# A change to a kernel

A Trainium2 kernel in raw Bass. Each change is traced through the code before it is run; then its result is given, and at the end why.

## The inputs

From the reference program:

~~~python
kernel_name = 'mk_xattn_seq_d2_seqx_r8_9a1179'
~~~

The reference program's inputs, by name, type and shape:

~~~text
x: float32 [4, 256, 256]
ctx_1024: float32 [4, 1601, 128]
mask_BxS2_bk0: bool [4, 1601]
L0_xattn_ln_q_g: float32 [256]
L0_xattn_ln_q_b: float32 [256]
L0_xattn_Wq: float32 [256, 1024]
L0_xattn_Wkv: float32 [128, 2048]
L0_xattn_Wo: float32 [1024, 256]
L0_xattn_attn_gate: float32 [1]
L0_xattn_ln_ff_g: float32 [256]
L0_xattn_ln_ff_b: float32 [256]
L0_xattn_W1: float32 [256, 1024]
L0_xattn_W2: float32 [1024, 256]
L0_xattn_ff_gate: float32 [1]
L1_xattn_W_mem: float32 [256, 128]
L1_xattn_W_gate: float32 [256, 512]
L1_xattn_b_gate: float32 [256]
L1_xattn_norm_w: float32 [256]
~~~

## The kernel

This version passes the check below. Parts that the changes do not touch are left out, as marked.

~~~python
import concourse.bass as bass
from concourse import mybir
from contextlib import ExitStack
import math
F32 = mybir.dt.float32
F32R = mybir.dt.float32r
U8 = mybir.dt.uint8
ACT = mybir.ActivationFunctionType
ALU = mybir.AluOpType
AX = mybir.AxisListType
P = 128
BIG = 2.0 ** 100
RECIPROCAL_PARTS = 4
PAIRS = 8
# ... lines 15 to 23 stand in the diff
               ("D", 7): "z.2 g.1.0 h.1.1 g.1.1", ("F", 7): "d.2 e.1.0 e.1.1"}
def items(words):
    return [(w[0],) + tuple(int(n) for n in w.split(".")[1:]) for w in words.split()]
def row_phase(j):
    out = [("M", j + 1, 0), ("S", j, 0), ("M", j + 1, 1)]
    for g in range(1, KEY_GROUPS):
        out += [("M", j + 1, g + 1), ("S", j, g)]
    return out
def full_phase(j):
# ... lines 33 to 35 left out
    for c in range(4):
        out += [("K", j + 2, c), ("L", j + 2, c), ("E", j - 1, c)]
        if c < len(units):
# ... lines 39 to 45 stand in the diff
    ahead = [i for i in body if i[1] >= AHEAD[i[0]] and i[0] != "a"]
    early = items("""X.1 B.1 T.1.0 c.1.0 T.1.1 c.1.1 T.1.2 c.1.2 T.1.3 c.1.3 Z.1 T.1.4 c.1.4 W.1 J.1 C.1 Y.1.0 Y.1.1 P.1.0 Y.1.2 P.1.1 Y.1.3 P.1.2 P.1.3 G.4
                     K.8.0 K.8.1 Q.4 L.8.0 M.8.0 M.8.1 I.1.0 K.8.2 L.8.1 M.8.2 M.8.3 K.8.3 V.4.0 I.1.1 L.8.2 M.8.4 M.8.5 V.4.1
# ... lines 49 to 53 left out
def cross_attention_kernel(nc, x, media, media_mask, ln_q_g, ln_q_b, Wq, Wkv, Wo, attn_gate,
                           ln_ff_g, ln_ff_b, W1, W2, ff_gate, W_mem, W_gate, b_gate, norm_w, out):
    BATCH, TOK, DIM = x.shape
    KEYS, MED = media.shape[1:]
    INNER = Wq.shape[1]
    FF = W1.shape[1]
    HD = 64
    QT = TOK // P
    DT = DIM // P
    FT = FF // P
    KT = -(-KEYS // P)
    TAIL = KEYS - (KT - 1) * P
    GROUPS = -(-KT // 2)
    KPAD = KEYS + KEYS % 2
    assert QT == 2 and DT == 2 and MED == P and TOK == 256 and KT % 2 == 1
    CHUNKS = [(0, 402), (402, 802), (802, 1202), (1202, KPAD)]
    NCH = len(CHUNKS)
# ... lines 71 to 78 left out
    ABANKS = 4
    BODY = body_order()
    FIRST = first_order(BODY)
    LAST = [k for i in BODY if i[1] < AHEAD[i[0]] for k in [i] + items(LAST_EXTRAS.get(i, ""))]
    assert sorted(FIRST) == sorted(i for i in BODY if i[1] >= AHEAD[i[0]] and i[0] != "a")
    USES_BANK = "TWGKVRAOM"
    def side_banks(order):
        table, n = {}, 0
        for item in order:
            if item[0] == "M":
                n += n % 2
            if item == ("G", PAIRS - 2):
# ... lines 91 to 97 stand in the diff
    FIRST_BANKS = dict(zip(items("""T.1.0 T.1.1 T.1.2 T.1.3 T.1.4 W.1 G.4 K.8.0 K.8.1 K.8.2 K.8.3 V.4.0 V.4.1 V.4.2 V.4.3
                                    K.9.0 K.9.1 K.9.2 R.8 K.9.3 V.4.4 V.4.5 V.4.6 G.5"""),
                           (0, 1, 2, 3, 0, 1, 2, 3, 0, 1, 2, 3, 0, 1, 3, 0, 1, 2, 3, 0, 0, 2, 1, 3)))
    def bank_of(order, item):
        own = FIRST_BANKS if order is FIRST else LAST_BANKS if order is LAST else BANK
        return own.get(item, BANK[item])
# ... lines 104 to 111 left out
        for item in order:
# ... lines 113 to 126 left out
    LANES = 2
    assert BATCH % LANES == 0
    with ExitStack() as ctx:
# ... lines 130 to 133 left out
        def ph(name, shape, dt=F32):
            starts[name] = used[0]
            used[0] += (mybir.dt.size(dt) * math.prod(shape[1:]) + 31) // 32 * 32
            return phase.enter_context(nc.sbuf_tensor(name, shape, dt))
# ... lines 138 to 143 left out
        gates = sb("gates", [P, 2])
        xs = sb("xs", [P, BATCH, QT, DIM])
# ... lines 146 to 149 left out
        nat0 = sb("nat0", [P, KT, MED])
        wk_hi, wk_lo = ph("wk_hi", [P, INNER], F32R), ph("wk_lo", [P, INNER], F32R)
        wv_hi, wv_lo = ph("wv_hi", [P, INNER], F32R), ph("wv_lo", [P, INNER], F32R)
# ... lines 153 to 159 stand in the diff
        inv8 = ph("inv8", [P, KEYS], U8)
        msum = ph("msum", [P, 6])
        part = ph("part", [P, TUNITS])
# ... lines 163 to 168 left out
        ring = ph("ring", [P, GROUPS, 2, 2, TOK])
        raw_kv = ring[:, 0:2, :, :, :].rearrange("p g h i q -> p (g h i q)")
        acc = ph("acc", [P, 2, 2, TOK])
# ... lines 172 to 182 stand in the diff
                if offset:
                    spot.enter_context(nc.sbuf_tensor(f"below_{name}", [P, offset], U8))
                return spot.enter_context(nc.sbuf_tensor(name, shape, dt))
        def spread(offset, name, shape, n, dt=F32):
# ... lines 187 to 192 stand in the diff
        MT_AT = 16 * KB + 2 * MT_SIZE
        assert starts["mt"] == MT_AT
        w2, w2_lo = at(0, "w2", [P, FT, DIM]), at(0, "w2_lo", [P, FT, DIM], F32R)
# ... lines 196 to 200 left out
        w1, w1_lo = at(MT_AT, "w1", [P, DT, FF]), at(MT_AT, "w1_lo", [P, DT, FF], F32R)
        w1_hi = at(MT_AT + 8 * KB, "w1_hi", [P, DT, FF], F32R)
        normw = at(MT_AT + 16 * KB, "normw", [P, DIM])
# ... lines 204 to 210 stand in the diff
        zts_lo = [at(spot, f"t_zt_lo{i}", [P, DT, TOK], F32R) for i, spot in enumerate(ZT_AT)]
        zts_hi = spread(DEAD_V, "t_zt_hi", [P, DT, TOK], 3, F32R) + [at(DEAD_K + 36 * KB, "t_zt_hi3", [P, DT, TOK], F32R)]
        wg = at(DEAD_V + 6 * KB, "wg", [P, 2 * DT, DIM])
# ... lines 214 to 217 left out
        mts_lo = spread(DEAD_RING + LANES * MT_SIZE, "t_mt_lo", [MED, KPAD], LANES, F32R)
        free = DEAD_RING + 2 * LANES * MT_SIZE
        gms_hi, gms_lo = spread(free, "t_gm_hi", [MED, TOK], LANES, F32R), spread(free + 2 * KB, "t_gm_lo", [MED, TOK], LANES, F32R)
# ... lines 221 to 229 stand in the diff
        ctx.enter_context(phase)
        psum = ctx.enter_context(nc.psum_tensor("psum", [P, 4096], F32))
        score_set = [psum[:, 1024 * i:1024 * (i + 1)] for i in range(2)]
        aux = [psum[:, 512 * i:512 * (i + 1)] for i in range(4, 8)]
# ... lines 234 to 240 stand in the diff
        ff2_psum = [aux[2], aux[3], aux[2], aux[3]]
        x2t_bank = [aux[0], aux[0], lane_bank[0][0], lane_bank[1][0]]
        gm_bank = [aux[1], aux[1], lane_bank[0][0], lane_bank[1][0]]
        PIECES = [(0, 1024), (1024, 1536), (1536, KEYS)]
        MEDIA_AT = [(0, 1024, 1536), (512, 512, 0)]
        NEAR_TILES = 8
        HALVES = ((0, NEAR_TILES * P), (NEAR_TILES * P, KEYS))
        PT_ORDER = [(lane, u) for groups in (range(4), range(4, GROUPS)) for lane in range(LANES) for u in groups]
# ... lines 249 to 264 stand in the diff
        S = {n: sem("s_" + n) for n in NAMES}
        S.update({(n, lane): sem(f"s_{n}_{lane}") for n in LANE_NAMES for lane in range(LANES)})
        S.update({(n, part): sem(f"s_{n}_{part}") for n in ("wk_in", "wv_in", "wq_in") for part in range(2)})
        TAIL_STEPS = 3 * LANES
        ROUNDS = BATCH // LANES
        def need(eng, name, it, per, k):
            if it * per + k > 0:
                eng.wait_ge(S[name], it * per + k)
        def upto(eng, name, b, k):
            if b * PER[name] + k > 0:
                eng.wait_ge(S[name], b * PER[name] + k)
        def emptied(eng, b, item):
# ... lines 277 to 287 left out
            elif kind == "A":
                upto(eng, "od_in", b, n + 1)
            elif kind == "W":
                upto(eng, "zt_in", b, n + 1)
# ... lines 292 to 298 stand in the diff
            return mm
        def hidden_psum(i, half):
            return first_hidden if (i, half) == (0, 0) else score_set[0] if half else score_set[1]
        def rows_of(t):
            return P if t < KT - 1 else TAIL
        def turned(u):
            return u * TURN * P, min((u + 1) * TURN * P, KEYS)
# ... lines 306 to 312 stand in the diff
            wq_v = Wq.rearrange("(t p) n -> p t n", p=P)
            for part, w in enumerate((slice(0, NEAR), slice(NEAR, INNER))):
                sp.dma_start(raw_kv[:, w], Wkv[:, w]).then_inc(S["wk_in", part], 16)
                sp.dma_start(wq[:, :, w], wq_v[:, :, w]).then_inc(S["wq_in", part], 16)
                sp.dma_start(raw_kv[:, INNER:2 * INNER][:, w], Wkv[:, INNER:2 * INNER][:, w]).then_inc(S["wv_in", part], 16)
# ... lines 318 to 324 stand in the diff
            ):
                sp.dma_start(dst, src).then_inc(S["weights_in"], 16)
            for b in range(BATCH - 1):
# ... lines 328 to 333 stand in the diff
            upto(sp, "k_full", BATCH - 1, PAIRS * NCH)
            upto(sp, "v_full", BATCH - 1, PAIRS // 2 * GROUPS)
            for dst, src in (
# ... lines 337 to 339 left out
            ):
                sp.dma_start(dst, src).then_inc(S["gate_weights_in"], 16)
            sp.dma_start(w2[:, :, :], W2.rearrange("(t p) n -> p t n", p=P)).then_inc(S["w2_in"], 16)
            sp.dma_start(normw[:, :], norm_w.rearrange("(a n) -> a n", a=1).broadcast_to([P, DIM]))\
                .then_inc(S["late_weights_in"], 16)
# ... lines 345 to 350 left out
            for i in range(BATCH):
                if i == LANES:
                    upto(sp, "ad_full", BATCH - 1, PAIRS)
                sp.dma_start(nats[i][:, 0:KT - 1, :], media_full[i, :, :, :]).then_inc(S[f"media_in{i // LANES}", i % LANES], 16)
                sp.dma_start(nats[i][0:TAIL, KT - 1, :], media_tail[i, :, :]).then_inc(S[f"media_in{i // LANES}", i % LANES], 16)
            for it in range(ROUNDS):
                store(it)
            for lane in range(LANES):
                sp.wait_ge(S["out_stored", lane], 16 * QT * ROUNDS)
        @block.gpsimd
        def _(pool):
# ... lines 362 to 373 left out
            def split_ff_weights(n, pieces):
                raw, hi, lo, landed = ((w1, w1_hi, w1_lo, "w1_in"), (w2, w2_hi, w2_lo, "w2_in"))[n]
                pool.wait_ge(S[landed], 16)
                for i in pieces:
                    at_once = [t.rearrange("p a n -> p (a n)")[:, 512 * i:512 * (i + 1)] for t in (hi, raw, lo)]
                    nc.gpsimd.tensor_copy(at_once[0], at_once[1]).then_inc(S["ff_w_hi"], 1)
                    pool.wait_ge(S["ff_w_hi"], 4 * n + i + 1)
# ... lines 381 to 386 stand in the diff
                    raw, hi, lo = [t.rearrange("p a n -> p (a n)")[:, 512 * n:512 * (n + 1)] for t in (wq, wq_hi, wq_lo)]
                    nc.gpsimd.tensor_copy(hi, raw).then_inc(S["wq_hi"], 1)
                    pool.wait_ge(S["wq_hi"], n + 1)
                    nc.gpsimd.tensor_tensor(lo, raw, hi.bitcast(F32), ALU.subtract).then_inc(S["wq_split"], 1)
            def next_media_lo(b):
                upto(pool, "mt_mixed", b, 2 * NCH)
                for c, (c0, c1) in enumerate(REAL_CHUNKS):
                    upto(pool, "mt_hi", b, NCH + c + 1)
                    nc.gpsimd.tensor_tensor(mt_lo[:, c0:c1], mt[:, c0:c1], mt_hi[:, c0:c1].bitcast(F32), ALU.subtract)\
                        .then_inc(S["mt_lo"], 1)
            def sums(b, next_batch):
                for j in range(PAIRS):
# ... lines 399 to 402 left out
                        .then_inc(S["acc_done"], 1)
                    for g in range(2, GROUPS - 1):
                        upto(pool, "p_ready", b, n0 + g + 1)
# ... lines 406 to 411 stand in the diff
                    if next_batch and j == 5:
                        next_media_lo(b)
                    if next_batch and j == 3:
                        upto(pool, "var_ready", b, 2)
                        reciprocal_root(0, "rstd_ready")
                    if not next_batch and j == 3:
                        pool.wait_ge(S["ff_var"], BATCH - 1)
                        nc.gpsimd.tensor_tensor(rstd[:, 0:BATCH - 1, :], var[:, 0:BATCH - 1, :], mhalf[:, 0:BATCH - 1, :],
                                                ALU.pow).then_inc(S["ff_rstd"], 1)
# ... lines 421 to 425 left out
            for n, w in enumerate((slice(0, NEAR), slice(NEAR, INNER))):
                if n:
                    pool.wait_ge(S["mt_lo"], NCH)
                for i, (name, lo, hi) in enumerate((("wk_in", wk_lo, wk_hi), ("wv_in", wv_lo, wv_hi))):
                    raw = raw_kv[:, i * INNER:(i + 1) * INNER]
                    pool.wait_ge(S[name, n], 16)
                    nc.gpsimd.tensor_copy(hi[:, w], raw[:, w]).then_inc(S["kv_hi"], 1)
                    pool.wait_ge(S["kv_hi"], 2 * n + i + 1)
                    nc.gpsimd.tensor_tensor(lo[:, w], raw[:, w], hi[:, w].bitcast(F32), ALU.subtract)\
                        .then_inc(S["kv_split"], 1)
            sums(0, True)
# ... lines 437 to 442 stand in the diff
                for lane in range(LANES):
                    for t in range(QT):
                        rms_root(it, lane, t)
        @block.scalar
        def _(act):
            def turned_in(i):
                act.wait_ge(S["ff_turned"], i + 1)
# ... lines 450 to 452 left out
                last.then_inc(S["ff_zfull"], 1)
            def gelu(i, half):
                act.wait_ge(S["ff_hidden"], 2 * i + half + 1)
                if half == 0 and i >= LANES:
                    act.wait_ge(S["ff_out"], i - LANES + 1)
                nc.scalar.activation(gts[i % LANES][:, 4 * half:4 * half + 4, :],
                                     hidden_psum(i, half).rearrange("p (c q) -> p c q", c=4), ACT.Gelu)\
                    .then_inc(S["ff_gelu"], 1)
            def x2_turned(i):
                act.wait_ge(S["x2t_psum"], i + 1)
                nc.scalar.copy(zts[i][:, :, :], x2t_bank[i].rearrange("p (t q) -> p t q", t=DT))\
                    .then_inc(S["x2t_ready"], 1)
            def memory_hi(i):
                act.wait_ge(S["gm_psum"], i + 1)
                nc.scalar.activation(gms_hi[i % LANES][:, :], gm_bank[i][:, 0:TOK], ACT.Copy, scale=L1_SCALE)\
                    .then_inc(S["gm_hi_ready"], 1)
# ... lines 469 to 473 left out
            def softmax(it, lane, t):
                need(act, ("l1_max", lane), it, QT, t + 1)
                for (c0, c1), den in ((HALVES[0], l1den0), (HALVES[1], l1den1)):
                    nc.scalar.activation(p1s[lane][:, t, c0:c1], lane_psum[lane][:, c0:c1], ACT.Exp,
                                         bias=l1max[lane][:, t:t + 1],
                                         accum_out=den[lane][:, t:t + 1]).then_inc(S["l1_exp", lane], 1)
# ... lines 480 to 489 left out
            def u_in(it, lane, tiles=(0, 1)):
                c0, c1 = tiles[0] * P, (tiles[-1] + 1) * P
                need(act, ("u_psum", lane), it, QT, tiles[-1] + 1)
                nc.scalar.copy(uts[lane][:, c0:c1], lane_bank[lane][3][:, c0:c1]).then_inc(S["u_ready", lane], len(tiles))
            def finish(it, lane, tiles=range(QT)):
                for t in tiles:
                    need(act, ("fused_ready", lane), it, QT, t + 1)
                    nc.scalar.activation(squares[lane][:, t, :], fuseds[lane][:, t, :], ACT.Square,
                                         accum_out=l1sum[lane][:, t:t + 1]).then_inc(S["square_ready", lane], 1)
            def media_hi(it, lane, piece):
                c0, c1 = PIECES[piece]
                at0 = MEDIA_AT[it][piece]
                need(act, ("media_t_psum", lane), it, len(PIECES), piece + 1)
                nc.scalar.copy(mts_hi[lane][:, c0:c1], lane_psum[lane][:, at0:at0 + c1 - c0]).then_inc(S["media_hi", lane], 1)
            act.dma_start(xs[:, 0, :, :], x_v[0, :, :, :]).then_inc(S["x0_in"], 16)
# ... lines 505 to 510 stand in the diff
                    nc.scalar.copy(norms[:, :, :], score_set[0][:, 0:4 * DT].rearrange("p (a t) -> p a t", a=4))\
                        .then_inc(S["norms_ready"], 1)
                    act.wait_ge(S["norms_ready"], 1)
                for item in order:
                    kind, n = item[0], item[1]
# ... lines 516 to 526 stand in the diff
                        upto(act, "mt_mixed", b, NCH * n + item[2] + 1)
                        nc.scalar.copy(mt_hi[:, c0:c1], mt[:, c0:c1]).then_inc(S["mt_hi"], 1)
                    elif kind == "c":
                        c0, c1 = turned(item[2])
                        upto(act, "mt_in", b, n * TUNITS + item[2] + 1)
                        nc.scalar.activation(mt[:, c0:c1], mt[:, c0:c1], ACT.Copy,
                                             accum_out=part[:, item[2]:item[2] + 1]).then_inc(S["part_in"], 1)
# ... lines 534 to 545 left out
                    elif kind == "a":
                        upto(act, "zt_in", b, n + 1)
                        nc.scalar.copy(zt_hi[:, :, :], zt[:, :, :]).then_inc(S["zt_hi"], 1)
                    elif kind == "G":
# ... lines 550 to 552 left out
                        nc.scalar.activation(q_hi[:, m:m + 2, :], bank.rearrange("p (a q) -> p a q", a=2),
                                             ACT.Copy, scale=qs[:, 0:1]).then_inc(S["q_hi"], 1)
                    elif kind == "K":
                        c0, c1 = CHUNKS[item[2]]
                        upto(act, "k_full", b, n * NCH + item[2] + 1)
                        nc.scalar.copy(k_hi[:, n % 2, c0:c1], bank[:, 0:c1 - c0]).then_inc(S["k_hi"], 1)
                    elif kind == "V":
                        u = item[2]
                        upto(act, "v_full", b, n * GROUPS + u + 1)
                        r = rows_of(2 * u)
                        w = 2 if 2 * u + 1 < KT else 1
# ... lines 564 to 575 stand in the diff
                        m = n * GROUPS + g
                        upto(act, "s_full", b, 2 * (m + 1))
                        if order is FIRST and item == ("S", PAIRS, 0):
# ... lines 579 to 589 left out
                    elif kind == "w":
                        act.wait_ge(S["wg_psum"], 1)
                        nc.scalar.copy(wg[:, :, :], gate_psum.rearrange("p (f n) -> p f n", f=2 * DT))\
                            .then_inc(S["wg_ready"], 1)
# ... lines 594 to 596 left out
            act.wait_ge(S["weights_in"], 16 * 3)
            nc.scalar.activation(gates[:, :], gates[:, :], ACT.Tanh).then_inc(S["gates_ready"], 1)
# ... lines 599 to 646 left out
        def _(dve):
# ... lines 648 to 653 left out
            nc.vector.memset(mt_lo[:, KEYS:KPAD].bitcast(F32), 0.0).then_inc(S["consts"], 1)
            dve.wait_ge(S["identity"], 3)
            nc.vector.tensor_copy(identr[:, :], ident[:, :]).then_inc(S["consts"], 1)
            dve.wait_ge(S["x0_in"], 16)
            def tail_step(instruction):
                steps[1] += 1
                instruction.then_inc(S["tail_step"], 1)
                dve.wait_ge(S["tail_step"], steps[1])
            def statistics(i):
# ... lines 663 to 669 left out
                nc.vector.tensor_scalar(var[:, i, :], mv[:, i, :, 1], LN_EPS, None, ALU.add).then_inc(S["ff_var"], 1)
# ... lines 671 to 705 left out
            def maximum(it, lane, t):
# ... lines 707 to 710 left out
                nc.vector.tensor_scalar(l1max[lane][:, t:t + 1], l1top[lane][:, 0:1], l1top[lane][:, 1:2], -1.0,
                                        ALU.max, ALU.mult).then_inc(S["l1_max", lane], 1)
# ... lines 713 to 720 left out
            def context(it, lane, tiles=range(QT)):
                need(dve, ("gx_ready", lane), it, 1, 1)
                for t in tiles:
                    need(dve, ("ctx_psum", lane), it, QT, t + 1)
                    bank = lane_bank[lane][2 + t]
# ... lines 726 to 735 left out
            def gate_of_tokens(it, lane):
                if it == 0 and lane == 0:
                    dve.wait_ge(S["gate_weights_in"], 16 * 3)
# ... lines 739 to 751 left out
            def mean_square(it, lane, tiles=range(QT)):
                for t in tiles:
                    need(dve, ("square_ready", lane), it, QT, t + 1)
                    nc.vector.tensor_scalar(var[:, lane, t:t + 1], l1sum[lane][:, t:t + 1], 1.0 / DIM, RMS_EPS,
                                            ALU.mult, ALU.add).then_inc(S["ssq_ready", lane], 1)
            def result(it, lane, tiles=range(QT)):
                need(dve, ("out_stored", lane), it, 16 * QT, 0)
                for t in tiles:
                    need(dve, ("rms_ready", lane), it, QT, t + 1)
                    nc.vector.scalar_tensor_tensor(ress[lane][:, t, :], fuseds[lane][:, t, :],
                                                   rstd[:, lane, t:t + 1], normw[:, :],
                                                   ALU.mult, ALU.mult).then_inc(S["out_ready", lane], 1)
            def attention(b, order):
# ... lines 765 to 769 left out
                for item in order:
                    kind, n = item[0], item[1]
                    if kind in USES_BANK:
                        bank = aux[bank_of(order, item)]
                    if kind == "X":
# ... lines 775 to 781 left out
                        nc.vector.tensor_scalar(var[:, 0, :], mv[:, 0, :, 1], LN_EPS, None, ALU.add)\
                            .then_inc(S["var_ready"], 1)
                    elif kind == "Z":
# ... lines 785 to 789 left out
                        last.then_inc(S["z_ready"], 1)
                    elif kind == "B":
                        upto(dve, "mask_summed", b, n + 1)
                        nc.vector.tensor_scalar(msum[:, 1:2], msum[:, 0:1], 0.5, None, ALU.is_le)
                        step(nc.vector.tensor_scalar(msum[:, 2:3], msum[:, 0:1], 1.0, None, ALU.max))
                        nc.vector.tensor_scalar(qs[:, :], msum[:, 1:2], -Q_SCALE, Q_SCALE, ALU.mult, ALU.add)\
# ... lines 796 to 807 stand in the diff
                        step(nc.vector.reduce_sum(msum[:, 4:5], part[:, :], axis=AX.X))
                        upto(dve, "inv_ready", b, n + 1)
                        step(nc.vector.tensor_scalar(msum[:, 5:6], msum[:, 4:5], msum[:, 3:4], None, ALU.mult))
                    elif kind == "Y":
                        c0, c1 = REAL_CHUNKS[item[2]]
                        nc.vector.scalar_tensor_tensor(mt[:, c0:c1], inv8[:, c0:c1], msum[:, 5:6], mt[:, c0:c1],
                                                       ALU.mult, ALU.add).then_inc(S["mt_mixed"], 1)
                    elif kind == "P" and order is FIRST:
                        c0, c1 = REAL_CHUNKS[item[2]]
                        upto(dve, "mt_hi", b, NCH * n + item[2] + 1)
                        nc.vector.tensor_tensor(mt_lo[:, c0:c1], mt[:, c0:c1], mt_hi[:, c0:c1].bitcast(F32),
                                                ALU.subtract).then_inc(S["mt_lo"], 1)
# ... lines 820 to 823 left out
                    elif kind == "Q":
                        upto(dve, "q_hi", b, n + 1)
                        bank = aux[bank_of(order, ("G", n))]
                        m = 2 * n % PAIRS
                        nc.vector.scalar_tensor_tensor(q_lo[:, m:m + 2, :], bank.rearrange("p (a q) -> p a q", a=2),
                                                       qs[:, 0:1], q_hi[:, m:m + 2, :].bitcast(F32),
                                                       ALU.mult, ALU.subtract).then_inc(S["q_lo"], 1)
# ... lines 831 to 836 left out
                    elif kind == "M":
# ... lines 838 to 844 left out
                        nc.vector.tensor_reduce(mx[:, t, :, c], pair[:, :, 0:min(c1, KEYS) - c0],
                                                axis=AX.X, op=ALU.max).then_inc(S["m_max"], 1)
                    elif kind == "N":
# ... lines 848 to 853 left out
                        nc.vector.tensor_scalar(negl[:, :, :, 0:HD // 2],
                                                m4[:, :, :].unsqueeze(3).broadcast_to([P, QT, 2, HD // 2]),
                                                -1.0, None, ALU.mult).then_inc(S["negl_ready"], 1)
                    elif kind == "U":
# ... lines 858 to 862 left out
                        nc.vector.tensor_tensor(acc[0:TAIL, :, 0, :], acc[0:TAIL, :, 0, :],
                                                ring[0:TAIL, GROUPS - 1, :, 0, :], ALU.add).then_inc(S["acc_ready"], 1)
                    elif kind == "E":
# ... lines 866 to 888 stand in the diff
                    elif kind == "d":
                        split_tokens(n)
                    elif kind == "e":
# ... lines 892 to 903 stand in the diff
                nc.vector.memset(mts_lo[lane][:, KEYS:KPAD].bitcast(F32), 0.0).then_inc(S["pad_ready", lane], 1)
            normalised(BATCH - 1)
            ff_sum(0)
            split_gelu(2, 0)
            dve.wait_ge(S["wctx_psum"], 1)
            nc.vector.tensor_copy(wctx[:, :], wctx_psum).then_inc(S["wctx_ready"], 1)
# ... lines 910 to 922 left out
            for it in range(ROUNDS):
# ... lines 924 to 944 left out
                else:
                    dve.wait_ge(S["late_weights_in"], 16)
# ... lines 947 to 969 left out
        def _(pe):
            mm = nc.tensor.matmul
# ... lines 972 to 979 left out
            def turn_z(i):
                pe.wait_ge(S["ff_z"], i + 1)
# ... lines 982 to 985 left out
                else:
                    pe.wait_ge(S["ff_gelu"], 1)
                transpose_tokens(turn_psum[i], zs[i]).then_inc(S["ff_turned"], 1)
            def turn_gate_weights():
                upto(pe, "p_ready", BATCH - 1, (PAIRS - 1) * GROUPS)
                pe.wait_ge(S["gate_weights_in"], 16 * 3)
# ... lines 992 to 995 left out
                last.then_inc(S["wg_psum"], 1)
            def hidden(i, half):
                pe.wait_ge(S["ff_zt"], i + 1)
                if (i, half) == (0, 0):
                    pe.wait_ge(S["ff_w_split"], 4)
# ... lines 1001 to 1004 left out
                else:
                    pe.wait_ge(S["ff_gelu"], 2 * (i - 1) + half + 1)
# ... lines 1007 to 1009 left out
                    last = split_mm(dst[:, (f % 4) * TOK:(f % 4 + 1) * TOK],
                                    [(w[:, t, c], z_t[i][:, t, :]) for t in range(DT)
                                     for w, z_t in ((w1_hi, zts_hi), (w1_lo, zts_hi), (w1_hi, zts_lo))])
# ... lines 1013 to 1019 stand in the diff
                hi, lo = gts_hi[i % LANES], gts_lo[i % LANES]
                for t in range(QT):
                    q = slice(t * P, (t + 1) * P)
                    for f in range(FT):
                        if t == 0 and f % 4 == 0:
                            pe.wait_ge(S["ff_gsplit"], 2 * i + f // 4 + 1)
# ... lines 1026 to 1028 left out
                last.then_inc(S["ff_out"], 1)
            def turn_x2(i):
                pe.wait_ge(S["x2_ready"], i + 1)
                if i == 0:
                    pe.wait_ge(S["wctx_ready"], 1)
                elif i == 1:
                    pe.wait_ge(S["x2t_ready"], 1)
                transpose_tokens(x2t_bank[i], xs[:, i, :, :]).then_inc(S["x2t_psum"], 1)
            def turned_memory(i):
                pe.wait_ge(S["x2t_ready"], i + 1)
                if i == 0:
                    pe.wait_ge(S["ff_zfull"], BATCH)
                elif i == 1:
                    pe.wait_ge(S["gm_lo_ready"], 1)
                for t in range(DT):
                    last = mm(gm_bank[i][:, 0:TOK], wm[:, t, :], zts[i][:, t, :], start=(t == 0), stop=(t == DT - 1))
                last.then_inc(S["gm_psum"], 1)
# ... lines 1046 to 1055 left out
            def scores(it, lane, t):
                if t == 0:
                    pe.wait_ge(S["gm_lo_ready"], it * LANES + lane + 1)
                    pe.wait_ge(S["pad_ready", lane], 1)
                q = slice(t * P, (t + 1) * P)
                hi, lo = mts_hi[lane], mts_lo[lane]
# ... lines 1062 to 1097 left out
            def combine_weights():
                pe.wait_ge(S["wg_ready"], 1)
                pe.wait_ge(S["ff_zfull"], 3)
# ... lines 1101 to 1104 left out
                last.then_inc(S["wctx_psum"], 1)
# ... lines 1106 to 1117 left out
            def attention(b, order):
# ... lines 1119 to 1123 left out
                for item in order:
                    kind, n = item[0], item[1]
                    if kind in USES_BANK:
                        bank = aux[bank_of(order, item)]
# ... lines 1128 to 1206 left out
                    elif kind == "S":
# ... lines 1208 to 1215 left out
                        if order is LAST and n == PAIRS - 1 and g < 2:
                            pe.wait_ge(*((S["wg_ready"], 1) if g else (S["ff_zfull"], 2)))
# ... lines 1218 to 1245 left out
                    elif kind == "D":
                        upto(pe, "acc_ready", b, n + 1)
                        bank = aux[bank_of(order, ("A", n))]
                        for h in range(2):
                            last = mm(bank[h * HD:(h + 1) * HD, TOK:2 * TOK], ones[:, 0:HD],
# ... lines 1251 to 1263 stand in the diff
                    elif kind == "w":
                        turn_gate_weights()
                    elif kind == "h":
                        hidden(n, item[2])
            attention(-1, FIRST)
            pe.wait_ge(S["weights_in"], 16 * 3)
# ... lines 1270 to 1285 left out
            pe.wait_ge(S["ff_gelu"], 2 * BATCH)
            turn_media(0, 0, 0, KT)
            pe.wait_ge(S["x2t_ready"], 2)
            pe.wait_ge(S["gm_lo_ready"], 2)
            turn_media(0, 1, 0, 8)
            ff_out(3)
            pe.wait_ge(S["x2_ready"], 3)
            turn_media(0, 1, 8, KT - 1)
            for it in range(ROUNDS):
                scores(it, 0, 0)
                if it == 0:
                    pe.wait_ge(S["x2_ready"], BATCH)
# ... lines 1298 to 1305 left out
                if it < ROUNDS - 1:
# ... lines 1307 to 1318 left out
                    pe.wait_ge(S["gm_lo_ready"], LANES * (it + 1) + 1)
# ... lines 1320 to 1322 left out
                    pe.wait_ge(S["gm_lo_ready"], LANES * (it + 1) + 2)
# ... lines 1324 to 1356 left out
~~~

## The check

Each version is built for the chip and then run in the instruction-level simulator with its race detector on. The run must end, and the outputs must be finite and agree with the reference within bounds. A version can fail by a data race, a semaphore race, a deadlock, NaN or inf, wrong values, a read of memory that it has not written, or a refusal by the build. The simulator fills memory that was never written with NaN and refuses most reads of bytes that still belong to an earlier tile.

## Change 1, to the kernel above

~~~diff
--- before.py
+++ after.py
@@ -15,9 +15,9 @@
 KEY_GROUPS = 7
 SCORE_STEPS = 8
 AHEAD = {"S": PAIRS, "M": PAIRS, "N": PAIRS, "R": PAIRS, "K": PAIRS, "L": PAIRS, "U": PAIRS, "A": PAIRS, "D": PAIRS, "E": PAIRS,
-         "F": PAIRS, "V": PAIRS // 2, "G": PAIRS // 2, "O": 1, "H": 1, "T": 1, "a": 1, "c": 1, "B": 1, "C": 1, "Y": 1, "P": 1, "X": 1, "Z": 1,
+         "F": PAIRS, "V": PAIRS // 2, "G": PAIRS // 2, "O": 1, "H": 1, "f": PAIRS, "T": 1, "a": 1, "c": 1, "B": 1, "C": 1, "Y": 1, "P": 1, "X": 1, "Z": 1,
          "W": 1, "I": 1, "J": 1, "Q": PAIRS // 2}
-FULL_EXTRAS = {2: "G.3 Q.3", 3: "T.1.0 T.1.1 T.1.2", 4: "T.1.3 T.1.4", 5: "W.1", 6: "G.4 Q.4", 7: "G.5 Q.5", 9: "O.0 H.0 G.6 Q.6"}
+FULL_EXTRAS = {2: "G.3 Q.3", 3: "T.1.0 T.1.1 T.1.2", 4: "T.1.3 T.1.4", 5: "O.0.0 H.0.0 W.1", 6: "G.4 Q.4", 7: "G.5 Q.5", 9: "O.0.1 H.0.1 G.6 Q.6"}
 COLUMN_EXTRAS = {2: "B.1 J.1", 3: "c.1.0 c.1.1 c.1.2 X.1", 4: "c.1.3 c.1.4 Z.1 C.1 Y.1.0 Y.1.1", 5: "a.1 Y.1.2 Y.1.3 P.1.0 P.1.1 P.1.2 P.1.3", 7: "I.1.0 I.1.1"}
 LAST_EXTRAS = {("A", 2): "s.0 s.1", ("A", 3): "s.2", ("A", 4): "n.0 n.1", ("A", 5): "n.2", ("F", 5): "z.0 z.1",
                ("U", 6): "d.0 d.1", ("A", 6): "w.0", ("S", 7, 6): "h.0.0 h.0.1 g.0.0 g.0.1", ("A", 7): "h.1.0 e.0.0 e.0.1",
@@ -39,7 +39,7 @@
             out.append(("V", n, units[c]))
     return out + [("F", j - 1), ("R", j + 1)]
 def column_phase(j):
-    return [("U", j)] + items(COLUMN_EXTRAS.get(j, "")) + [("A", j), ("D", j)]
+    return [("U", j), ("f", j - 1)] + items(COLUMN_EXTRAS.get(j, "")) + [("A", j), ("D", j)]
 def body_order():
     return [i for j in range(2, PAIRS + 2) for i in row_phase(j) + full_phase(j) + column_phase(j)]
 def first_order(body):
@@ -91,7 +91,7 @@
                 n += 2
             if item[0] in USES_BANK:
                 table[item] = n % ABANKS
-                n += 2 if item[0] == "M" else 1
+                n += 2 if item[0] == "M" else ABANKS if item == ("O", 0, 0) else 1
         return table
     BANK = side_banks(BODY)
     LAST_BANKS = side_banks(LAST[:LAST.index(("R", PAIRS - 1))])
@@ -153,7 +153,7 @@
         mt_hi, mt_lo = ph("mt_hi", [MED, KPAD], F32R), ph("mt_lo", [MED, KPAD], F32R)
         mt = ph("mt", [MED, KEYS])
         wq, wq_hi = ph("wq", [P, DT, INNER]), ph("wq_hi", [P, DT, INNER], F32R)
-        mask8 = ph("mask8", [P, BATCH, KEYS], U8)
+        mask8 = ph("mask8", [P, KEYS], U8)
         k_hi, k_lo = ph("k_hi", [P, 2, KPAD], F32R), ph("k_lo", [P, 2, KPAD], F32R)
         q_hi, q_lo = ph("q_hi", [P, PAIRS, TOK], F32R), ph("q_lo", [P, PAIRS, TOK], F32R)
         maskrow = ph("maskrow", [P, KPAD], F32R)
@@ -172,11 +172,11 @@
         mx = ph("mx", [P, QT, 2, NCH])
         m4 = ph("m4", [P, QT, 2])
         negl = ph("negl", [P, QT, 2, HD], F32R)
-        nm = ph("nm", [P, TOK], F32R)
         od = ph("od", [P, 2 * TOK])
-        rec = ph("rec", [P, TOK])
-        wo = ph("wo", [P, PAIRS, DIM])
-        ot = ph("ot", [P, PAIRS, TOK])
+        rec = ring[:, GROUPS - 1, 0, 1, :]
+        wo, wo_hi = ph("wo", [P, PAIRS, DIM]), ph("wo_hi", [P, PAIRS, DIM], F32R)
+        HALF = PAIRS // 2
+        ot_hi, ot_lo = ph("ot_hi", [P, HALF, TOK], F32R), ph("ot_lo", [P, HALF, TOK], F32R)
         phase.close()
         def at(offset, name, shape, dt=F32):
             with ExitStack() as spot:
@@ -187,6 +187,8 @@
             size = (4 * math.prod(shape[1:]) + 31) // 32 * 32
             return [at(offset + i * size, f"{name}{i}", shape, dt) for i in range(n)]
         KB = 1024
+        nm = at(starts["ring"] + 4 * ((GROUPS - 1) * 4 + 3) * TOK, "nm", [P, TOK], F32R)
+        wo_lo = at(starts["wo"], "wo_lo", [P, PAIRS, DIM], F32R)
         wq_lo = at(starts["wq"], "wq_lo", [P, DT, INNER], F32R)
         zt_hi, zt_lo = at(starts["z"], "zt_hi", [P, DT, TOK], F32R), at(starts["zt"], "zt_lo", [P, DT, TOK], F32R)
         MT_SIZE = 4 * KPAD + 24
@@ -204,7 +206,7 @@
         wctx = at(MT_AT + 17 * KB, "wctx", [MED, 2 * DIM])
         DEAD_Z, DEAD_V, DEAD_K, DEAD_RING = [starts[t] for t in ("z", "v", "k_hi", "ring")]
         DEAD_WQ = MT_AT + 19 * KB
-        zs = spread(DEAD_Z, "t_z", [P, QT, DIM], 2) + [at(DEAD_WQ + 4 * KB, "t_z2", [P, QT, DIM])]
+        zs = spread(DEAD_Z, "t_z", [P, QT, DIM], 2) + [at(DEAD_K + 28 * KB, "t_z2", [P, QT, DIM])]
         zs.append(at(DEAD_K + 32 * KB, "t_z3", [P, QT, DIM]))
         ZT_AT = [DEAD_WQ, DEAD_WQ + 2 * KB, DEAD_V + 10 * KB, DEAD_K + 34 * KB]
         zts = [at(spot, f"t_zt{i}", [P, DT, TOK]) for i, spot in enumerate(ZT_AT)]
@@ -221,9 +223,9 @@
         cxs, gxs, gate_s, fuseds, squares, ress = (
             spread(free + 4 * KB * (i + 1), name, [P, QT, DIM], LANES)
             for i, name in enumerate(("t_cx", "t_gx", "t_gate", "t_fused", "t_square", "t_res")))
-        uts = spread(DEAD_WQ + 6 * KB, "t_u", [MED, TOK], LANES)
+        uts = spread(DEAD_Z, "t_u", [MED, TOK], LANES)
         l1top, l1max, l1den0, l1den1, l1rec, l1sum = (
-            spread(DEAD_WQ + 8 * KB + 64 * i, name, [P, QT], LANES)
+            spread(DEAD_Z + 2 * KB + 64 * i, name, [P, QT], LANES)
             for i, name in enumerate(("t_top", "t_max", "t_den", "t_den_far", "t_rec", "t_sum")))
         p1s = [at(0, "t_p10", [P, QT, KPAD]), at(MT_AT, "t_p11", [P, QT, KPAD])]
         pts = spread(DEAD_K, "t_pt", [P, KT, TOK], LANES)
@@ -234,7 +236,7 @@
         aux_pair = [psum[:, 1024 * i:1024 * (i + 1)].rearrange("p (h n) -> p h n", h=2) for i in (2, 3)]
         lane_psum = [psum[:, 2048 * lane:2048 * (lane + 1)] for lane in range(LANES)]
         lane_bank = [[lane_psum[lane][:, 512 * i:512 * (i + 1)] for i in range(4)] for lane in range(LANES)]
-        assert BANK["A", 6] == 0 and BANK["A", 7] == BANK["R", 7] == 3 and BANK["O", 0] == 2
+        assert BANK["A", 6] == 0 and BANK["A", 7] == BANK["R", 7] == 3 and BANK["O", 0, 1] == 2
         turn_psum = [score_set[1][:, 0:512], score_set[1][:, 512:1024], aux[0], aux[1]]
         gate_psum, wctx_psum = score_set[0], aux[0]
         first_hidden = psum[:, 2560:3584]
@@ -249,16 +251,16 @@
         PER = {"media_in": 32,
                "t_full": TUNITS, "w_full": 1, "g_full": PAIRS // 2, "k_full": NCH * PAIRS, "v_full": GROUPS * PAIRS // 2,
                "m_full": 2 * SCORE_STEPS * PAIRS, "r_full": PAIRS, "s_full": 2 * GROUPS * PAIRS, "ad_full": PAIRS,
-               "o_full": 1,
+               "o_full": 2, "ot_made": PAIRS, "ot_hi": PAIRS,
                "zt_hi": 1, "zt_lo": 1, "k_hi": NCH * PAIRS, "v_in": GROUPS * PAIRS // 2, "q_hi": PAIRS // 2, "zt_in": 1, "nm_in": PAIRS,
                "p_ready": GROUPS * PAIRS, "od_in": PAIRS, "mt_hi": NCH, "part_in": TUNITS,
                "k_lo": NCH * PAIRS, "m_max": SCORE_STEPS * PAIRS, "m4_ready": PAIRS, "negl_ready": PAIRS,
                "q_lo": PAIRS // 2, "mt_in": TUNITS, "rec_ready": RECIPROCAL_PARTS * PAIRS, "ot_ready": PAIRS,
-               "x1_ready": 1, "mt_mixed": NCH, "mt_lo": NCH, "inv_ready": 1, "qs_ready": 1, "var_ready": 1, "z_ready": 1,
+               "x1_ready": 2, "mt_mixed": NCH, "mt_lo": NCH, "inv_ready": 1, "qs_ready": 1, "var_ready": 1, "z_ready": 1,
                "maskrow_ready": 2, "attention_step": 6, "mask_summed": 1,
                "acc_done": (GROUPS - 2) * PAIRS, "acc_folded": PAIRS, "acc_ready": PAIRS, "rstd_ready": 1}
         NAMES = list(PER) + """norms_in norms_psum norms_ready weights_in consts identity kv_hi kv_split
-            wq_hi wq_split w1_in w2_in ff_w_hi ff_w_split ff_zfull ff_gsplit gates_ready gate_weights_in wg_psum wg_ready wctx_psum wctx_ready late_weights_in ff_var ff_rstd ff_z ff_turned ff_zt ff_hidden ff_gelu ff_out x2_ready x2t_psum x2t_ready gm_psum gm_hi_ready gm_lo_ready x0_in x_in mask0_in media0_in tail_step""".split()
+            wo_hi wo_split mask_in wq_hi wq_split w1_in w2_in ff_w_hi ff_w_split ff_zfull ff_gsplit gates_ready gate_weights_in wg_psum wg_ready wctx_psum wctx_ready late_weights_in ff_var ff_rstd ff_z ff_turned ff_zt ff_hidden ff_gelu ff_out x2_ready x2t_psum x2t_ready gm_psum gm_hi_ready gm_lo_ready x0_in x_in mask0_in media0_in tail_step""".split()
         LANE_NAMES = """cx_ready media_in1 media_in0 media_t_psum media_hi media_lo pad_ready
             l1_scores l1_max l1_exp pt_psum pt_act pt_dve u_psum u_ready gx_psum gx_ready ctx_psum ctx_ready
             gate_ready fused_ready square_ready ssq_ready rms_ready out_ready out_stored""".split()
@@ -292,7 +294,7 @@
             elif kind == "G":
                 upto(eng, "q_lo", b, n + 1)
             elif kind == "O":
-                upto(eng, "x1_ready", b, n + 1)
+                upto(eng, "x1_ready", b, 2 * n + item[2] + 1)
         def split_mm(dst, parts):
             for n, (a, m) in enumerate(parts):
                 mm = nc.tensor.matmul(dst, a, m, start=(n == 0), stop=(n == len(parts) - 1))
@@ -306,7 +308,7 @@
         block = ctx.enter_context(nc.Block())
         @block.sync
         def _(sp):
-            sp.dma_start(mask8[:, 0, :], media_mask[0:1, :].broadcast_to([P, KEYS])).then_inc(S["mask0_in"], 16)
+            sp.dma_start(mask8[:, :], media_mask[0:1, :].broadcast_to([P, KEYS])).then_inc(S["mask0_in"], 16)
             sp.dma_start(nat0[:, 0:2 * TURN, :], media_full[0, :, 0:2 * TURN, :]).then_inc(S["media0_in"], 16)
             sp.dma_start(nat0[:, 2 * TURN:KT - 1, :], media_full[0, :, 2 * TURN:KT - 1, :]).then_inc(S["media_in"], 16)
             sp.dma_start(nat0[0:TAIL, KT - 1, :], media_tail[0, :, :]).then_inc(S["media_in"], 16)
@@ -318,7 +320,6 @@
             sp.dma_start(wo[:, :, :], Wo.rearrange("(t p) n -> p t n", p=P)).then_inc(S["weights_in"], 16)
             for i in range(1, BATCH):
                 sp.dma_start(xs[:, i, :, :], x_v[i, :, :, :]).then_inc(S["x_in"], 16)
-                sp.dma_start(mask8[:, i, :], media_mask[i:i + 1, :].broadcast_to([P, KEYS])).then_inc(S["x_in"], 16)
             for dst, src in (
                 (gates[:, 0:1], attn_gate.rearrange("(a n) -> a n", a=1).broadcast_to([P, 1])),
                 (gates[:, 1:2], ff_gate.rearrange("(a n) -> a n", a=1).broadcast_to([P, 1])),
@@ -328,6 +329,9 @@
                 upto(sp, "t_full", b, TUNITS)
                 sp.dma_start(nat0[:, 0:KT - 1, :], media_full[b + 1, :, :, :]).then_inc(S["media_in"], 16)
                 sp.dma_start(nat0[0:TAIL, KT - 1, :], media_tail[b + 1, :, :]).then_inc(S["media_in"], 16)
+                for name in ("mt_in", "inv_ready", "mask_summed"):
+                    upto(sp, name, b, PER[name])
+                sp.dma_start(mask8[:, :], media_mask[b + 1:b + 2, :].broadcast_to([P, KEYS])).then_inc(S["mask_in"], 16)
             upto(sp, "mt_lo", BATCH - 1, NCH)
             upto(sp, "g_full", BATCH - 1, PAIRS // 2)
             sp.dma_start(w1[:, :, :], W1.rearrange("(t p) n -> p t n", p=P)).then_inc(S["w1_in"], 16)
@@ -381,6 +385,17 @@
                     nc.gpsimd.tensor_tensor(at_once[2], at_once[1], at_once[0].bitcast(F32), ALU.subtract)\
                         .then_inc(S["ff_w_split"], 1)
             FF_PIECES = {2: (0, (0, 1)), 4: (0, (2, 3)), 6: (1, (0, 1)), 7: (1, (2, 3))}
+            def split_output_weights(pieces):
+                pool.wait_ge(S["weights_in"], 16 * 3)
+                for n in pieces:
+                    raw, hi, lo = [t.rearrange("p a n -> p (a n)")[:, 512 * n:512 * (n + 1)] for t in (wo, wo_hi, wo_lo)]
+                    nc.gpsimd.tensor_copy(hi, raw).then_inc(S["wo_hi"], 1)
+                    pool.wait_ge(S["wo_hi"], n + 1)
+                    nc.gpsimd.tensor_tensor(lo, raw, hi.bitcast(F32), ALU.subtract).then_inc(S["wo_split"], 1)
+            def output_lo(b, n):
+                upto(pool, "ot_hi", b, n + 1)
+                nc.gpsimd.tensor_tensor(ot_lo[:, n % HALF, :], rec, ot_hi[:, n % HALF, :].bitcast(F32), ALU.subtract)\
+                    .then_inc(S["ot_ready"], 1)
             def split_query_weights(pieces):
                 upto(pool, "g_full", 0, PAIRS // 2)
                 for n in pieces:
@@ -406,6 +421,12 @@
                         upto(pool, "acc_done", b, a0 + g - 1)
                         nc.gpsimd.tensor_tensor(acc[:, :, :, :], acc[:, :, :, :], ring[:, g, :, :, :], ALU.add)\
                             .then_inc(S["acc_done"], 1)
+                    if b or j:
+                        upto(pool, "acc_ready", b, j + 1)
+                        output_lo(b, j - 1)
+                    if b == 0 and j < 2:
+                        upto(pool, "acc_ready", b, j + 1)
+                        split_output_weights((2 * j, 2 * j + 1))
                     if b == 0 and j in (2, 3):
                         upto(pool, "acc_ready", b, j + 1)
                         split_query_weights((0, 1) if j == 2 else (2, 3))
@@ -437,6 +458,7 @@
             for b in range(1, BATCH - 1):
                 sums(b, True)
             sums(BATCH - 1, False)
+            output_lo(BATCH - 1, PAIRS - 1)
             pool.wait_ge(S["ff_var"], BATCH)
             reciprocal_root(BATCH - 1, "ff_rstd")
             for it in range(ROUNDS):
@@ -505,6 +527,11 @@
             for i, row in enumerate((ln_q_g, ln_q_b, ln_ff_g, ln_ff_b)):
                 act.dma_start(normrows[i * DT:(i + 1) * DT, :], row.rearrange("(t p) -> t p", p=P))\
                     .then_inc(S["norms_in"], 16)
+            def output_hi(b, n):
+                upto(act, "ot_made", b, n + 1)
+                if n >= HALF:
+                    upto(act, "o_full", b, n // HALF)
+                nc.scalar.copy(ot_hi[:, n % HALF, :], rec).then_inc(S["ot_hi"], 1)
             def attention(b, order):
                 if order is FIRST:
                     act.wait_ge(S["norms_psum"], 1)
@@ -516,11 +543,10 @@
                     if kind in USES_BANK:
                         bank = aux[bank_of(order, item)]
                     if kind == "B":
-                        if order is FIRST:
-                            act.wait_ge(S["mask0_in"], 16)
+                        act.wait_ge(*((S["mask0_in"], 16) if order is FIRST else (S["mask_in"], 16 * (b + 1))))
                         upto(act, "qs_ready", b, n)
                         upto(act, "mt_lo", b, NCH)
-                        nc.scalar.activation(mt[:, :], mask8[:, b + 1, :], ACT.Copy, accum_out=msum[:, 0:1])\
+                        nc.scalar.activation(mt[:, :], mask8[:, :], ACT.Copy, accum_out=msum[:, 0:1])\
                             .then_inc(S["mask_summed"], 1)
                     elif kind == "P":
                         c0, c1 = REAL_CHUNKS[item[2]]
@@ -564,12 +590,14 @@
                         nc.scalar.copy(v[0:r, n % 2, 2 * u:2 * u + w, :],
                                        bank[0:r, 0:w * 256].rearrange("p (t n) -> p t n", t=w))\
                             .then_inc(S["v_in"], 1)
+                    elif kind == "f":
+                        output_hi(b, n)
                     elif kind == "R":
                         upto(act, "r_full", b, n + 1)
                         nc.scalar.copy(nm[:, :], bank[:, 0:TOK]).then_inc(S["nm_in"], 1)
                     elif kind == "D":
                         upto(act, "ad_full", b, n + 1)
-                        upto(act, "ot_ready", b, n)
+                        upto(act, "ot_made", b, n)
                         nc.scalar.copy(od[:, :], aux[bank_of(order, ("A", n))]).then_inc(S["od_in"], 1)
                     elif kind == "S":
                         g = item[2]
@@ -796,12 +824,12 @@
                             .then_inc(S["qs_ready"], 1)
                         step(nc.vector.reciprocal(msum[:, 3:4], msum[:, 2:3]))
                     elif kind == "J":
-                        nc.vector.tensor_scalar(inv8[:, :], mask8[:, b + 1, :], msum[:, 1:2], 0.5, ALU.max, ALU.is_lt)\
+                        nc.vector.tensor_scalar(inv8[:, :], mask8[:, :], msum[:, 1:2], 0.5, ALU.max, ALU.is_lt)\
                             .then_inc(S["inv_ready"], 1)
                     elif kind == "T":
                         c0, c1 = turned(item[2])
                         upto(dve, "t_full", b, n * TUNITS + item[2] + 1)
-                        nc.vector.scalar_tensor_tensor(mt[:, c0:c1], mask8[:, b + 1, c0:c1], msum[:, 1:2],
+                        nc.vector.scalar_tensor_tensor(mt[:, c0:c1], mask8[:, c0:c1], msum[:, 1:2],
                                                        bank[:, 0:c1 - c0], ALU.max, ALU.mult).then_inc(S["mt_in"], 1)
                     elif kind == "C":
                         upto(dve, "part_in", b, (n + 1) * TUNITS)
@@ -866,23 +894,23 @@
                         i, w = item[2], TOK // RECIPROCAL_PARTS
                         if i == 0:
                             upto(dve, "od_in", b, n + 1)
+                            upto(dve, "ot_ready", b, n)
                         nc.vector.reciprocal(rec[:, i * w:(i + 1) * w], od[:, TOK + i * w:TOK + (i + 1) * w])\
                             .then_inc(S["rec_ready"], 1)
                     elif kind == "F":
                         upto(dve, "rec_ready", b, (n + 1) * RECIPROCAL_PARTS)
-                        if n == PAIRS:
-                            upto(dve, "o_full", b, 1)
-                        nc.vector.tensor_tensor(ot[:, n % PAIRS, :], od[:, 0:TOK], rec[:, :], ALU.mult)\
-                            .then_inc(S["ot_ready"], 1)
+                        nc.vector.tensor_tensor(rec, od[:, 0:TOK], rec, ALU.mult).then_inc(S["ot_made"], 1)
                     elif kind == "H":
-                        upto(dve, "o_full", b, n + 1)
+                        upto(dve, "o_full", b, 2 * n + item[2] + 1)
+                        if item[2]:
+                            upto(dve, "x1_ready", b, 1)
                         for t in range(QT):
                             last = nc.vector.scalar_tensor_tensor(
-                                xs[:, b, t, :], aux[bank_of(order, ("O", n))][:, t * DIM:(t + 1) * DIM], gates[:, 0:1],
+                                xs[:, b, t, :], aux[bank_of(order, ("O",) + item[1:])][:, t * DIM:(t + 1) * DIM], gates[:, 0:1],
                                 xs[:, b, t, :], ALU.mult, ALU.add)
                         last.then_inc(S["x1_ready"], 1)
                     elif kind == "s":
-                        upto(dve, "x1_ready", 0, n + 1)
+                        upto(dve, "x1_ready", n, 2)
                         statistics(n)
                     elif kind == "n":
                         normalised(n)
@@ -892,12 +920,12 @@
                         split_gelu(n, item[2])
                 assert steps[0] in (0, PER["attention_step"]), steps[0]
             attention(-1, FIRST)
-            dve.wait_ge(S["x_in"], 32 * (BATCH - 1))
+            dve.wait_ge(S["x_in"], 16 * (BATCH - 1))
             dve.wait_ge(S["gates_ready"], 1)
             for b in range(BATCH - 1):
                 attention(b, BODY)
             attention(BATCH - 1, LAST)
-            dve.wait_ge(S["x1_ready"], BATCH)
+            upto(dve, "x1_ready", BATCH - 1, 2)
             statistics(BATCH - 1)
             for lane in range(LANES):
                 nc.vector.memset(mts_hi[lane][:, KEYS:KPAD].bitcast(F32), 0.0)
@@ -1013,7 +1041,7 @@
                 last.then_inc(S["ff_hidden"], 1)
             def ff_out(i):
                 if i == 0:
-                    pe.wait_ge(S["x1_ready"], BATCH)
+                    upto(pe, "x1_ready", BATCH - 1, 2)
                     pe.wait_ge(S["ff_w_split"], 8)
                 elif i >= 2:
                     pe.wait_ge(S["x2_ready"], i - 1)
@@ -1251,13 +1279,20 @@
                                       acc[:, h, 0, :], start=True, stop=True)
                         last.then_inc(S["ad_full"], 1)
                     elif kind == "O":
-                        if order is LAST:
+                        if order is LAST and item[2]:
                             pe.wait_ge(S["ff_gelu"], 1)
-                        upto(pe, "ot_ready", b, PAIRS)
+                        if b == 0:
+                            pe.wait_ge(S["wo_split"], 4)
+                        i0 = HALF * item[2]
+                        upto(pe, "ot_ready", b, i0 + HALF - 1)
                         for t in range(QT):
-                            for i in range(PAIRS):
-                                last = mm(bank[:, t * DIM:(t + 1) * DIM], ot[:, i, t * P:(t + 1) * P], wo[:, i, :],
-                                          start=(i == 0), stop=(i == PAIRS - 1))
+                            q = slice(t * P, (t + 1) * P)
+                            for i in range(HALF):
+                                if t == 0 and i == HALF - 1:
+                                    upto(pe, "ot_ready", b, i0 + HALF)
+                                for k, (o, w) in enumerate(((ot_hi, wo_hi), (ot_hi, wo_lo), (ot_lo, wo_hi))):
+                                    last = mm(bank[:, t * DIM:(t + 1) * DIM], o[:, i, q], w[:, i0 + i, :],
+                                              start=(i == k == 0), stop=(i == HALF - 1 and k == 2))
                         last.then_inc(S["o_full"], 1)
                     elif kind == "z":
                         turn_z(n)
~~~

### Trace

1. The hunks, in order.
- Orders: `"f": PAIRS` in `AHEAD`; O and H split into `O.0.0 H.0.0` (full phase 5) and `O.0.1 H.0.1` (phase 9); `("f", j - 1)` after `U`.
- `side_banks`: `("O", 0, 0)` advances n by `ABANKS`.
- `mask8` shrinks to one row. `nm` and `rec` move into ring group 6. `wo_hi`, `wo_lo`, `ot_hi`, `ot_lo` replace the plain `wo`/`ot` operands.
- `t_z2`, `uts` and the l1 scratch move.
- Semaphores: `ot_made`, `ot_hi`, `wo_hi`, `wo_split`, `mask_in` are new; `o_full` and `x1_ready` become 2 per batch.
- SP loads `mask8` per batch; `x_in` loses the mask increments.
- Pool gains `split_output_weights` and `output_lo`; ACT gains `output_hi`.
- DVE: E waits `ot_ready`, F writes in place, H has two halves.
- PE: O runs 3 products per pair over half of the pairs.

2. Orders. `f` in BODY runs f.1 to f.8. f.8 is pair 0 of the next batch, like F.8. It enters `ahead` by the same table, so FIRST's assert can hold. How the omitted part of `first_order` places it is not shown; a late place still serves, since its first waiter is pool j=1. LAST keeps f.1 to f.7, O.0.0 and O.0.1.

3. Banks. With n advanced by 4, `O.0.0` takes n % 4 and the next user (W.1 in BODY) takes the same bank. Can W.1 overwrite O's result? The tracker of previous users is left out, but `emptied` now has `upto(eng, "x1_ready", b, 2 * n + item[2] + 1)`, that is 1 for O.0.0, and H.0.0 precedes W.1 in the order. No cycle arises, and all other bank numbers stay. O.0.1 keeps bank 2 by assert. That bank lies in `first_hidden` (psum 2560:3584), and LAST's O.0.1 keeps the `ff_gelu` wait. O.0.0 in LAST runs before any hidden matmul.

4. Mask row. In FIRST, B waits `mask0_in` 16. SP at b=0 waits `mt_in` TUNITS, `inv_ready` 1 and `mask_summed` 1, all of them batch 0's readers, then loads `media_mask[1]`. Body 0's B waits `mask_in` 16*1; the last one, b=2, waits 48. Do J and T read before the DMA lands? DVE's B waits `mask_summed`, which ACT raises only after `mask_in`, and J and T follow on DVE. This closes. Only one mask DMA can be in flight, so 16 cannot be made up by two. `x_in` gets 3 DMAs and the wait is `16 * (BATCH - 1)` = 48.

5. Ring spares. KT is odd (PIECES and seven groups give 13 tiles), so group 6 holds one tile. U reads `ring[0:TAIL, GROUPS - 1, :, 0, :]`; pool sums whole groups only up to 5. `rec` is element (6*4+1)*256, `nm` is (6*4+3)*256; both have i=1. Byte offset of nm: 4*27*256 = 27648, its end 28672, exactly ring's end. `raw_kv` uses groups 0:2 only. The exp lines for group 6 are left out; nothing printed writes i=1 there.

6. `rec` lifetime, pair n. E.n.0 waits `ot_ready(b,n)`: pool has finished pair n-1, and pool itself waited `ot_hi(n)`, so both readers are done. F waits the four `rec_ready` parts, writes rec elementwise in place, and increments `ot_made`. ACT f.n waits `ot_made(n+1)`, copies to `ot_hi`; pool then subtracts into `ot_lo`. ACT's D waits `ot_made(b,n)` before it overwrites `od`, which F(n-1) has read. Closed by those waits.

7. Slots of `ot_hi`/`ot_lo`, 4 each. f.4 waits `o_full(b,1)`: O.0.0 has read slots 0 to 3. f.8 waits `o_full(b,2)`: O.0.1 is done. f.1 to f.3 of the next batch follow f.8 on ACT. Pool's low writes follow `ot_hi`, so they inherit the order. For FIRST, b=-1, the count is -2+2=0, no wait.

8. Deadlock around O.0.0? It needs `ot_ready(b,4)`, that is output_lo(b,3), in pool j=4 after `acc_ready(b,5)`, which is U.4 in column 4; f.3 is in column 4 also. O.0.0 is in full 5. Pool j=3 also waits `var_ready` from X.1 in column 3, earlier again. E.5 in full 6 needs output_lo(b,4), placed in pool j=5 before `next_media_lo`. No cycle.

9. Around O.0.1: it needs output_lo(b,7). For b<3 that is sums(b+1), j=0: `output_lo(b, -1)` waits `ot_hi` (b+1)*8 and uses slot -1 % 4 = 3, right for pair 7. It waits `acc_ready` of U.8, column 8, before full 9. E.8's wait for the same event is met likewise. At b=0, j=0 the call is skipped. For batch 3 the call follows `sums(BATCH - 1, False)`; f.7 is kept in LAST, and E.7 needs output_lo(3,6) after U.7 and f.6, both in column 7. Calls total 7+8+8+8+1 = 32 = 4*8.

10. Weights. `wo` is 2048 columns = 4 pieces. Pool waits `weights_in` 48 (wo plus two gates), copies hi, waits n+1, subtracts in place into `wo_lo`. PE waits `wo_split` 4 at b=0. Pieces run at j=0 and 1; U.8 does not depend on them, and U.9 waits only behind the pieces of j=0, which need `weights_in`, U.8's `acc_ready` and their own `wo_hi`. All matmul operands are F32R with F32R writers. `start=(i == k == 0)` is true once per t. The second t's start clears the bank's bits, not data, as the Trainium skill states for PSUM; the first t is already complete, so its sum stands.

11. H. H.0.0 waits `o_full` 2b+1, H.0.1 2b+2 and `x1_ready(b,1)`, ordering the read-modify-write of xs. `upto("x1_ready", n, 2)` gives 2, 4, 6 for s.0 to s.2; the final waits give 8. These agree with two increments per batch.

12. Moved tail buffers. With KPAD near 1602, k_hi plus k_lo take about 25632 bytes. `t_z2` at 28672 to 30720 falls on q_hi pairs 2 to 4. It is written at n.2, after A.5; DVE's U.5 has waited a chain through pair 5's p_ready, hence PE's S.5, and TensorE matmuls complete in program order by the Trainium skill's TensorE page. Pairs up to 4 are finished. `pts` end at 26624 and t_z3 starts at 32768, so neither meets it. The old place would meet k_hi now that mask8 is smaller. `uts` and l1 take DEAD_Z to +2432 bytes, over t_z0/t_z1, whose transposes precede the scores on PE.

13. `zts[1]` at DEAD_WQ+2 KiB overlaps wq_hi and mask8; the last mask readers were in body 2, and w1's DMA already waits for G. The mts_lo and gm regions over rec and nm are written after `x1_ready` 8 or through later PE results.

14. Space: +16 KiB for wo_hi and the two ot halves, minus 10 KiB for nm, rec and ot, minus about 4.8 KiB of mask: about +1.2 KiB. The total cannot be formed. Semaphores come to about 150; the core has 256, of which some are reserved.

15. Weighing: no fault follows from the printed lines. The riskiest new access is E rewriting `rec` while ACT and pool still read it, closed by `upto(dve, "ot_ready", b, n)`. Residual risk sits in the omitted bank tracker, `first_order` and the space total. The forecast is a pass.

Verdict before the run: it passes the check (chance of passing: 82 in 100).

### Result

The version passed the check. It also gave the right result on a Trainium2 chip.

## Why change 1 passed

A near version failed with a data race:

~~~text
RaceCondition: Single-core race (core 0)
READ(k_hi) without proper synchronization with prior op WRITE(t_z2) which is DVE instruction #806, but this READ is only synchronized with DVE instructions through #805.
Prior Instruction I-3911 : DVE TensorScalarPtr wait:S[s_ff_rstd]>=1 out=[dt.float32@t_z2_set:[[512, 128], [1, 256]]] in=[dt.float32@xs_set+1024:[[2048, 128], [1, 256]], dt.float32@mv_set+8:[[16, 128], [1, 1]], dt.float32@rstd_set+4:[[8, 128], [1, 1]]] op0=AluOpType.subtract reverse0=False op1=AluOpType.mult reverse1=False apply_transpose=False is_tensor_scalar_addr=False is_scalar_tensor_tensor=False is_tensor_tensor_scan=False negate_second_output=False 
[cut]
~~~

From that version to this one:

~~~diff
--- before.py
+++ after.py
@@ -22,5 +22,5 @@
 LAST_EXTRAS = {("A", 2): "s.0 s.1", ("A", 3): "s.2", ("A", 4): "n.0 n.1", ("A", 5): "n.2", ("F", 5): "z.0 z.1",
                ("U", 6): "d.0 d.1", ("A", 6): "w.0", ("S", 7, 6): "h.0.0 h.0.1 g.0.0 g.0.1", ("A", 7): "h.1.0 e.0.0 e.0.1",
-               ("D", 7): "z.2 g.1.0 h.1.1 g.1.1", ("F", 7): "f.7 d.2 e.1.0 e.1.1"}
+               ("D", 7): "z.2 g.1.0 h.1.1 g.1.1", ("F", 7): "d.2 e.1.0 e.1.1"}
 def items(words):
     return [(w[0],) + tuple(int(n) for n in w.split(".")[1:]) for w in words.split()]
@@ -207,5 +207,5 @@
         DEAD_Z, DEAD_V, DEAD_K, DEAD_RING = [starts[t] for t in ("z", "v", "k_hi", "ring")]
         DEAD_WQ = MT_AT + 19 * KB
-        zs = spread(DEAD_Z, "t_z", [P, QT, DIM], 2) + [at(DEAD_WQ + 4 * KB, "t_z2", [P, QT, DIM])]
+        zs = spread(DEAD_Z, "t_z", [P, QT, DIM], 2) + [at(DEAD_K + 28 * KB, "t_z2", [P, QT, DIM])]
         zs.append(at(DEAD_K + 32 * KB, "t_z3", [P, QT, DIM]))
         ZT_AT = [DEAD_WQ, DEAD_WQ + 2 * KB, DEAD_V + 10 * KB, DEAD_K + 34 * KB]
@@ -224,7 +224,7 @@
             spread(free + 4 * KB * (i + 1), name, [P, QT, DIM], LANES)
             for i, name in enumerate(("t_cx", "t_gx", "t_gate", "t_fused", "t_square", "t_res")))
-        uts = spread(DEAD_WQ + 6 * KB, "t_u", [MED, TOK], LANES)
+        uts = spread(DEAD_Z, "t_u", [MED, TOK], LANES)
         l1top, l1max, l1den0, l1den1, l1rec, l1sum = (
-            spread(DEAD_WQ + 8 * KB + 64 * i, name, [P, QT], LANES)
+            spread(DEAD_Z + 2 * KB + 64 * i, name, [P, QT], LANES)
             for i, name in enumerate(("t_top", "t_max", "t_den", "t_den_far", "t_rec", "t_sum")))
         p1s = [at(0, "t_p10", [P, QT, KPAD]), at(MT_AT, "t_p11", [P, QT, KPAD])]
~~~

The passing version is free of this race because `t_z2` lies over bytes that are dead when it is written. In LAST, `n.2` runs after `A.5`, while pairs 6 and 7 still need K.

With `mask8` cut to one row, `k_hi` starts lower. Taking KPAD as 1602, `mt` fills 6432 bytes, `wq` and `wq_hi` 16384, `mask8` 1632, so `k_hi` starts at MT_AT + 24448. The near version's `at(DEAD_WQ + 4 * KB, "t_z2", ...)` spans MT_AT + 23552 to 25600, so its last 1152 bytes fall in `k_hi` slot 0, the slot of even pairs. Pair 6 is then live.

The message names exactly this: `WRITE(t_z2)` by DVE, then `READ(k_hi)` synchronized only through #805. The reader is not named; it is likely a TensorE score matmul of pair 6.

`at(DEAD_K + 28 * KB, "t_z2", ...)` puts it at 28672 to 30720 from `k_hi`, past `k_lo`'s end (25664), in `q_hi` pairs 2 to 4, whose scores are over by then. The four-row `mask8` of the kernel before the change reached MT_AT + 29248 and covered the old place.

The rule comes from the code's address arithmetic and the message: a buffer placed by offset needs its last readers ordered before its first write.

The trace in hindsight. The forecast was right. Step 12 decided it: it placed `t_z2` in `q_hi` pairs 2 to 4 and said the old place "would meet k_hi now that mask8 is smaller", which is the near version's race. No step that the forecast rests on is false; step 14 takes the 4800 bytes saved on `mask8` as 4.8 KiB, where they are about 4.7, so its net growth is about 1.3 KiB. Its chain from U.5 back to the scores of pair 5 rests on left-out lines, and step 15 named `rec` as the riskiest access instead. Step 3's "W.1 in BODY" as next bank user, step 5's exp of group 6 and step 2's place of `f` also rest on left-out lines. The pass settles these doubts and the space total, which step 14 could not form.

To carry over. When a change shrinks or removes a phase buffer, recompute the start of every buffer after it and compare each tile placed by a fixed offset with what is still being read there at its first write.
